# A change to a kernel

A Trainium2 kernel in raw Bass. Each change is traced through the code before it is run; then its result is given, and at the end why.

## The inputs

From the reference program:

~~~python
kernel_name = 'mk_seq_postln_d1_jaxref_r8_bbe017'
_drawn_inputs = setup_inputs
def setup_inputs(seed: int=0):
    np.random.seed(seed)
    _w = jnp.asarray
    def _L0_attn_setup():
        import jax, jax.numpy as jnp
        import numpy as np
        B, L, D_IN, D_OUT, H = (4, 256, 128, 128, 16)
        DH = D_OUT // H
        EPS = 1e-06
        def _rmsnorm(x, w):
            var = jnp.mean(jnp.square(x), axis=-1, keepdims=True)
            return x * jax.lax.rsqrt(var + EPS) * w
        key = jax.random.key(seed)
        ks = jax.random.split(key, 12)
        s_in = 1.0 / np.sqrt(D_IN)
        s_out = 1.0 / np.sqrt(D_OUT)
        return {'x': jax.random.normal(ks[0], (B, L, D_IN), jnp.float32), 'Wq': jax.random.normal(ks[1], (D_OUT, D_IN), jnp.float32) * s_in, 'Wk': jax.random.normal(ks[2], (D_OUT, D_IN), jnp.float32) * s_in, 'Wv': jax.random.normal(ks[3], (D_OUT, D_IN), jnp.float32) * s_in, 'Wg': jax.random.normal(ks[4], (D_OUT, D_IN), jnp.float32) * s_in, 'Wb': jax.random.normal(ks[5], (D_OUT, D_IN), jnp.float32) * s_in, 'Wa': jax.random.normal(ks[6], (H, D_IN), jnp.float32) * s_in, 'dt_bias': jnp.ones((H,), jnp.float32), 'A_log': jnp.log(jax.random.uniform(ks[7], (H,), jnp.float32, 0.001, 16.0)), 'norm_w': jnp.ones((DH,), jnp.float32), 'Wo': jax.random.normal(ks[8], (D_OUT, D_OUT), jnp.float32) * s_out, 'bo': jnp.zeros((D_OUT,), jnp.float32)}
    _L0_attn_in = _L0_attn_setup()
    def _L0_ffn_setup():
        import jax, jax.numpy as jnp
        import numpy as np
        S, B, H, I, E = (64, 2, 128, 352, 8)
        key = jax.random.key(seed)
        ks = jax.random.split(key, 5)
        return {'hidden_states': jax.random.normal(ks[0], (S, B, H), dtype=jnp.float32), 'router_w': jax.random.normal(ks[1], (E, H), dtype=jnp.float32) * 0.02, 'gate_w': jax.random.normal(ks[2], (E, I, H), dtype=jnp.float32) * 0.02, 'up_w': jax.random.normal(ks[3], (E, I, H), dtype=jnp.float32) * 0.02, 'down_w': jax.random.normal(ks[4], (E, H, I), dtype=jnp.float32) * 0.02}
    _L0_ffn_in = _L0_ffn_setup()
    _d = {'L0_attn_x': _L0_attn_in['x'], 'L0_attn_Wq': _L0_attn_in['Wq'], 'L0_attn_Wk': _L0_attn_in['Wk'], 'L0_attn_Wv': _L0_attn_in['Wv'], 'L0_attn_Wg': _L0_attn_in['Wg'], 'L0_attn_Wb': _L0_attn_in['Wb'], 'L0_attn_Wa': _L0_attn_in['Wa'], 'L0_attn_dt_bias': _L0_attn_in['dt_bias'], 'L0_attn_A_log': _L0_attn_in['A_log'], 'L0_attn_norm_w': _L0_attn_in['norm_w'], 'L0_attn_Wo': _L0_attn_in['Wo'], 'L0_attn_bo': _L0_attn_in['bo'], 'L0_ffn_router_w': _L0_ffn_in['router_w'], 'L0_ffn_gate_w': _L0_ffn_in['gate_w'], 'L0_ffn_up_w': _L0_ffn_in['up_w'], 'L0_ffn_down_w': _L0_ffn_in['down_w']}
    _x0 = _d['L0_attn_x']
    _d['L0_attn_x'] = jax.random.normal(jax.random.fold_in(jax.random.key(seed), 1), (16, 512, 128), dtype=_x0.dtype)
    del _x0
    return _d
def setup_inputs(seed=0):
    import zlib
    import numpy as np
    out = dict(_drawn_inputs(seed))
    spreads = {'L0_attn_dt_bias': (1.0, 0.6), 'L0_attn_norm_w': (1.0, 0.2), 'L0_attn_bo': (0.0, 0.1)}
    factors = {'L0_ffn_router_w': 6.232,
     'L0_ffn_gate_w': 5.903,
     'L0_ffn_up_w': 5.862,
     'L0_ffn_down_w': 5.863}
    for name, (base, spread) in spreads.items():
        noise = np.random.default_rng([zlib.crc32(name.encode()), seed]).standard_normal(out[name].shape)
        drawn = base * np.exp(spread * noise) if base else spread * noise
        out[name] = jnp.asarray(drawn.astype(out[name].dtype))
    for name, factor in factors.items():
        out[name] = (out[name] * factor).astype(out[name].dtype)
    return out
~~~

## The kernel

This version passes the check below. Parts that the changes do not touch are left out, as marked.

~~~python
from contextlib import ExitStack
import concourse.bass as bass
from concourse import mybir
F32 = mybir.dt.float32
I32 = mybir.dt.int32
ALU = mybir.AluOpType
ACT = mybir.ActivationFunctionType
AX = mybir.AxisListType.X
P = 128
NB, L, D = 16, 512, 128
H, DH = 16, 8
T, C = 32, 4
NW, NCH = L // T, T // C
WN = NB * T
NN = NB * NCH
TW = WN // P
NT = NW * TW
E, I = 8, 352
IC = (I + P - 1) // P
# ... lines 20 to 25 stand in the diff
HV = NB // 2
CB = 4 * WN
class Steps:
    def __init__(self, sem):
        self.sem, self.at = sem, {}
def block_kernel(nc, t):
    ctx = ExitStack()
    with ctx:
        def sb(name, shape, dt=F32):
            return ctx.enter_context(nc.sbuf_tensor(name, shape, dt))
        def sem(name):
            return ctx.enter_context(nc.semaphore(name))
# ... lines 38 to 47 left out
        ones = sb("ones", [P, P])
# ... lines 49 to 56 left out
        none_f = sb("none_f", [P, 1])
        x1_all = sb("x1_all", [P, NT, D + 1])
        logits = sb("logits", [P, NT, E])
        token = logits[:, :, :].rearrange("p t e -> p (t e)")[:, 0:NT]
# ... lines 61 to 64 left out
        place = sb("place", [P, NT], I32)
        region_at = sb("region_at", [P, E])
        end_at = [sb(f"end_at{n}", [P, E]) for n in range(3)]
# ... lines 68 to 80 stand in the diff
        att.__enter__()
        def sa(name, shape):
            return att.enter_context(nc.sbuf_tensor(name, shape, F32))
        def two_a(name, shape):
# ... lines 85 to 135 left out
        s_const, s_setup, s_neg_a = sem("s_const"), sem("s_setup"), sem("s_neg_a")
        s_wk, s_early, s_zero, s_head = sem("s_wk"), sem("s_early"), sem("s_zero"), sem("s_head")
        s_xct = [sem(f"s_xct{n}") for n in range(2)]
        s_xres, s_fold = sem("s_xres"), sem("s_fold")
        s_kst, s_qst, s_vst, s_bst, s_zst, s_yst = (sem(f"s_{n}st") for n in "kqvbzy")
        s_kld, s_qld, s_vld, s_bld, s_zld, s_yld = (sem(f"s_{n}ld") for n in "kqvbzy")
        act, dve, pool, pe = (Steps(sem(f"s_{n}")) for n in ("act", "dve", "pool", "pe"))
# ... lines 143 to 145 left out
        KEPT, EARLY = 21, 5
        PE_TAIL, ACT_TAIL, DVE_TAIL = 12, 10, 12
        FILL_AT, AHEAD = 22, 4
        w_tile = [sb(f"w_tile{n}", [P, I + IC * P]) for n in range(NG)]
        xs_t = [sb(f"xs_t{n}", [P, P]) for n in range(NX)]
        silu = two("silu", [P, IC * P])
        hid = [sb(f"hid{n}", [P, IC * P]) for n in range(NH)]
        res2_sq = two("res2_sq", [P, D + 1])
        var2, rstd2, newton = sb("var2", [P, NF]), sb("rstd2", [P, NF]), sb("newton", [P, 3])
# ... lines 155 to 161 left out
        tail_cand, tail_before = (side[:, n:n + TW * E].rearrange("p (t e) -> p t e", e=E) for n in (SIDE, SIDE + TW * E))
        tail_top, tail_place = (side[:, n:n + TW] for n in (SIDE + 2 * TW * E, SIDE + 2 * TW * E + TW))
# ... lines 164 to 169 stand in the diff
        s_w = [sem(f"s_w{n}") for n in range(NG)]
        s_wpad, s_wdown = sem("s_wpad"), sem("s_wdown")
        s_xturn, s_xt, s_gate, s_up, s_silu, s_hid, s_down, s_sum, s_var, s_rstd, s_norm = (
            sem(f"s_{n}") for n in ("xturn", "xt", "gate", "up", "silu", "hid", "down", "sum", "var2", "rstd2", "norm"))
        s_newton = sem("s_newton")
        down_ps = pb[1:3]
        def turn_ps(tile):
            if tile < EARLY:
                return pb[5][:, IC * P:]
            return pb[0] if tile < TA or tile % 2 == 0 else pb[7]
        def g_ps(tile):
            return pb[5] if tile < TA or tile % 2 == 0 else pb[3]
        def u_ps(tile):
            return pb[6] if tile < TA or tile % 2 == 0 else pb[4]
        def same_bank(tile):
            return tile - 1 if tile < TA else tile - 2
        def zv_ps(win):
            return post_ps if win == 2 else pre_ps[:, 2, :]
        def count_of(r):
            bank = post_ps if r < NW - 4 else side
# ... lines 190 to 240 stand in the diff
            row = side[0:1, SB * E:SB * E + SB]
# ... lines 242 to 257 stand in the diff
                if k == 5:
                    ins = v.tensor_tensor(whole, whole, done_a[:, 0:E], ALU.subtract)
                if k == 6:
                    ins = v.tensor_tensor_scan(counts, ones[0:1, 0:E], whole, 0.0, ALU.mult, ALU.add)
                if k == 7:
                    ins = v.tensor_tensor(past, over_s(counts), iota_t[:, 0:SB].unsqueeze(2).to_broadcast([1, SB, E]), ALU.is_le)
                if k == 8:
                    ins = v.tensor_reduce(expert_f[:, :], past[:, :, 0:E - 1], AX, ALU.add)
                if k == 9:
                    ins = v.tensor_copy(expert_at[1][:, :], expert_f[:, :])
                if k == 10:
                    ins = v.tensor_scalar(shifted, whole, -float(P), float(REGION), ALU.mult, ALU.add)
                if k == 11:
                    ins = v.scalar_tensor_tensor(shifted, done_a[:, 1:E + 1], float(P), shifted, ALU.mult, ALU.add)
                if k == 12:
                    ins = v.scalar_tensor_tensor(coef[:, :], done_a[:, 0:E], -float(P), shifted, ALU.mult, ALU.add)
                if k == 13:
                    ins = v.tensor_tensor(past, past, over_s(coef[:, :]), ALU.mult)
# ... lines 276 to 283 left out
                ins.then_inc(s_table_b, 1)
        def to_sorted(eng, t0, t1):
            for m in range(t0, t1):
                eng.indirect_dma_start(t["x_sorted"], bass.IndirectOffsetOnAxis(ap=place[:, m:m + 1], axis=0),
                                       x1_all[:, m, :], None).then_inc(s_sorted_a if m < WA * TW else s_sorted, 16)
# ... lines 289 to 297 left out
        def row_and_expert(eng, tile):
            if tile not in place_of:
                part, at = slot(tile)
                last = min(at + 4, (TA, NF - TA)[part])
                if part == 1 and at == 0:
                    eng.wait_ge(s_table_b, n_table_b)
# ... lines 304 to 314 left out
        def load_rows(eng, tile):
            row = row_and_expert(eng, tile) >> (E.bit_length() - 1)
            after_scatter(eng, tile - NR)
            eng.dma_start(xs[tile % NR][:, :], t["x_sorted"][bass.ds(row, P), :]).then_inc(s_xs[tile % NR], 16)
        def fill_regions(eng):
            eng.wait_ge(s_table_b, 2)
            for half in range(2):
# ... lines 322 to 324 left out
                for row in starts:
                    eng.dma_start(t["x_sorted"][bass.ds(row, P), :], no_token[:, :]).then_inc(s_pad, 16)
        def finish_sync(eng):
# ... lines 328 to 330 left out
            eng.wait_ge(s_sorted, 16 * (NT - WA * TW))
# ... lines 332 to 338 left out
            for n in range(NO):
                eng.wait_ge(s_scat[n], 16 * len(range(n, NF, NO)))
        def expert_turn(eng, tile):
            if tile < NF:
                eng.wait_ge(s_xs[tile % NR], 16 * (tile // NR + 1))
                after(eng, s_xt, same_bank(tile))
                if tile < EARLY:
                    after(eng, s_silu, tile - 2)
                nc.tensor.transpose(turn_ps(tile)[:, 0:P], xs[tile % NR][:, 0:D], ident[:, :]).then_inc(s_xturn, 1)
        def expert_gate_up(eng, tile):
            if 0 <= tile < NF:
                after(eng, s_xt, tile + 1 if tile + 1 < EARLY else tile)
                eng.wait_ge(s_w[tile % NG], 16 * (tile // NG + 1))
                for g, ps, done, free in ((0, g_ps, s_gate, s_silu), (1, u_ps, s_up, s_hid)):
                    after(eng, free, same_bank(tile))
                    for c in range(IC):
                        last = nc.tensor.matmul(ps(tile)[:, c * P:(c + 1) * P],
                                                w_tile[tile % NG][:, g * I + c * P:g * I + (c + 1) * P],
                                                xs_t[tile % NX][:, :], start=True, stop=True)
                    last.then_inc(done, 1)
        def expert_down(eng, tile):
            if 0 <= tile:
# ... lines 361 to 367 stand in the diff
                    last = nc.tensor.matmul(down_ps[tile % 2][:, 0:D], hid[tile % NH][:, c * P:(c + 1) * P],
                                            down_we[:, c, :, :].rearrange("p e d -> p (e d)")[:, bass.ds(at, D)],
                                            start=(c == 0), stop=(c == IC - 1))
                last.then_inc(s_down, 1)
        def expert_pe(eng, step):
            expert_turn(eng, step + 3)
            expert_gate_up(eng, step + 2)
            expert_down(eng, step)
        def finish_pe(eng):
            for step in range(PE_TAIL, NF):
                expert_pe(eng, step)
        def expert_turned(eng, tile):
            if tile < NF:
                after(eng, s_xturn, tile)
                after(eng, s_up, tile - NX)
                nc.scalar.activation(xs_t[tile % NX][:, :], turn_ps(tile)[:, 0:P], ACT.Copy).then_inc(s_xt, 1)
        def expert_square(eng, tile):
            if 0 <= tile < NF:
                after(eng, s_sum, tile)
                after(eng, s_var, tile - 2)
                nc.scalar.activation(res2_sq[tile % 2][:, :], res2[tile % NV][:, :], ACT.Square, scale=D ** -0.5,
                                     accum_out=var2[:, tile:tile + 1]).then_inc(s_var, 1)
        def expert_silu(eng, tile):
            if 0 <= tile < NF:
                after(eng, s_gate, tile)
                after(eng, s_hid, tile - 2)
                nc.scalar.activation(silu[tile % 2][:, :], g_ps(tile)[:, 0:IC * P], ACT.Silu).then_inc(s_silu, 1)
        def expert_act(eng, step):
            expert_turned(eng, step + 3)
            expert_square(eng, step - 1)
            expert_silu(eng, step + 2)
        mid = list(range(KEPT - 4, NF - 18, 3))
        last = mid[-1]
        ends = [(0, KEPT - 4), (last, last + 3)] + [(a, a + 2) for a in range(last + 3, NF - 2, 2)] + [(NF - 2, NF - 1), (NF - 1, NF)]
# ... lines 402 to 430 left out
        def finish_act(eng):
            def norm(tile):
# ... lines 433 to 439 left out
                nc.scalar.activation(rows_out[tile % NO][:, :], res2[tile % NV][:, 0:D], ACT.Copy,
                                     scale=rstd2[:, tile:tile + 1]).then_inc(s_norm, 1)
# ... lines 442 to 471 left out
        def expert_hid(eng, tile, first=0, last=IC):
            if 0 <= tile < NF:
# ... lines 474 to 477 left out
                at = slice(first * P, last * P)
                ins = nc.vector.tensor_tensor(hid[tile % NH][:, at], u_ps(tile)[:, at], silu[tile % 2][:, at], ALU.mult)
                if last == IC:
# ... lines 481 to 487 left out
        def finish_dve(eng):
# ... lines 489 to 491 left out
            for n, step in enumerate(range(DVE_TAIL, NF + 1)):
                if n < 9:
                    table_b(eng, 2 * n, 2 * n + 2)
                expert_dve(eng, step)
        def pads(eng):
# ... lines 497 to 503 stand in the diff
        def spread(flat):
            return flat.rearrange("(b m n) -> m b n", b=NB // 2, m=P)
# ... lines 506 to 508 left out
                                          for k in range(4))
        z_dram = z_dram[0:P * 2 * T]
# ... lines 511 to 517 stand in the diff
                self.steps, self.eng, self.dry = steps, eng, dry
                self.win, self.ahead, self.near, self.prv, self.old = win, win + 2, win + 1, win - 1, win - 2
                self.load, self.pre = 0 <= win + 2 < NW, 0 <= win + 1 < NW
                self.route = 0 <= win - 3 < NW - 3
                self.chain, self.post, self.out = 0 <= win < NW, 0 <= win - 1 < NW, 0 <= win - 2 < NW - 3
                self.last, self.tail, self.start = win == NW - 1, win == NW, win == -1
            def step(self, label, win, ins):
                if self.dry:
                    self.steps.at[label, win] = len(self.steps.at) + 1
                else:
                    ins().then_inc(self.steps.sem, 1)
            def wait(self, steps, label, win):
                if not self.dry and (label, win) in steps.at:
                    self.eng.wait_ge(steps.sem, steps.at[label, win])
            def wait_dma(self, s, n):
                if not self.dry and n > 0:
                    self.eng.wait_ge(s, 16 * n)
# ... lines 535 to 537 left out
        def pe_body(b):
# ... lines 539 to 619 left out
            def residual(win):
# ... lines 621 to 629 left out
                if win == 0 and not b.dry:
                    b.eng.wait_ge(s_fold, n_fold)
                b.wait(act, "logits", win - 1)
                b.wait(dve, "ends", min(win - 1, NW - 5))
# ... lines 634 to 687 left out
            if b.last:
# ... lines 689 to 696 left out
                if not b.dry:
                    expert_turn(b.eng, 0)
                turn(o)
                if not b.dry:
                    expert_pe(b.eng, -2)
                b.wait(act, "y_r0", p)
# ... lines 703 to 714 stand in the diff
                    expert_turn(b.eng, 3)
                    expert_gate_up(b.eng, 2)
                late_chunks("y1_6", 6, 7)
                return
            if b.tail:
                if not b.dry:
                    expert_turn(b.eng, 4)
                    expert_gate_up(b.eng, 3)
# ... lines 723 to 725 left out
                if not b.dry:
                    expert_turn(b.eng, 5)
                    expert_gate_up(b.eng, 4)
# ... lines 729 to 735 left out
                b.wait(dve, "ends", NW - 4)
# ... lines 737 to 759 left out
                b.wait(dve, "ends", NW - 3)
                count(NW - 2)
                router(p)
                if not b.dry:
                    expert_pe(b.eng, 10)
                    expert_pe(b.eng, 11)
                b.wait(dve, "before", NW - 2)
                b.wait(dve, "ends", NW - 2)
                count(NW - 1)
                return
            if b.load:
# ... lines 771 to 776 left out
                if w:
                    b.wait(dve, "qkd2", a - 2)
# ... lines 779 to 785 stand in the diff
                    for _ in range(3):
                        i = mm(y_ps[w % 2], ident[:, :], x_ct[a % 2][:, :], start=True, stop=True, skip_group_check=True)
# ... lines 788 to 794 left out
            if b.load:
# ... lines 796 to 830 left out
        def act_body(b):
# ... lines 832 to 902 left out
            def variance(win):
                b.wait(pe, "attn", win)
                b.wait(act, "ln_ln", win - 1)
                for i in range(TW):
                    b.step(f"var{i}", win, lambda: A(post_sq[:, i, :], post_ps[:, i * D:(i + 1) * D], ACT.Square,
                                                     accum_out=var[:, i:i + 1]))
                b.wait(act, f"var{TW - 1}", win)
                b.wait(act, "x1_3", win - 1)
            def log_root(win):
                b.step("ln_ln", win, lambda: A(rstd[:, :], var[:, :], ACT.Ln, bias=ln_eps[:, 0:1], scale=1.0 / D))
                b.wait(act, "ln_ln", win)
                b.step("ln_r", win, lambda: A(rstd[:, :], rstd[:, :], ACT.Exp, scale=-0.5))
            def squared_root(win):
                b.step("ln_ln", win, lambda: A(rstd[:, :], var[:, :], ACT.Copy, bias=LN_EPS, scale=1.0 / D))
            def x1(win):
# ... lines 918 to 922 left out
                for i in range(TW):
                    b.step(f"x1_{i}", win, lambda: A(x1_all[:, at + i, 0:D], post_ps[:, i * D:(i + 1) * D], ACT.Copy,
                                                     scale=rstd[:, i:i + 1]))
            def x1_turned(win):
                b.wait(pe, "turn", win)
                b.wait(pe, "router", win - 1)
                b.step("x1_ct", win, lambda: A(x1_ct[:, :, :], post_ps.rearrange("p (i n) -> p i n", i=TW), ACT.Copy))
            def router_logits(win):
                at = win * TW
# ... lines 932 to 947 stand in the diff
                b.wait(pe, "z", 0)
                b.step("z_s", 0, lambda: A(z_s[0:H, :], pb[7][0:H, :], ACT.Copy))
# ... lines 950 to 952 left out
                b.step("k_r", 0, lambda: A(k_sq[:, :], k_sq[:, :], ACT.Exp, scale=-0.5))
                b.wait(pe, "q", 0)
                b.step("kq_s", 0, lambda: A(kq_s[:, 1, :], pb[6], ACT.Copy))
                if not b.dry:
                    b.eng.wait_ge(s_head, 32)
                    A(neg_a[:, :], neg_a[:, :], ACT.Exp).then_inc(s_neg_a, 1)
                    nc.scalar.preload_act_table_set("silu_and_others")
                b.wait(pe, "b", 0)
                b.step("tanh", 0, lambda: A(beta[:, :], y_ps[0], ACT.Tanh, scale=0.5))
                b.wait(act, "tanh", 0)
                b.step("beta", 0, lambda: A(beta[:, :], beta[:, :], ACT.Copy, bias=0.5, scale=0.5))
# ... lines 964 to 972 left out
                if not b.dry:
                    nc.scalar.preload_act_table_set("natural_log_exp_and_others")
                    b.eng.wait_ge(s_setup, n_setup)
# ... lines 976 to 991 left out
                b.step("beta", 1, lambda: A(beta[:, :], ctx_t[:, :], ACT.Copy, bias=0.5, scale=0.5))
# ... lines 993 to 1000 left out
            if b.last:
# ... lines 1002 to 1008 left out
                x1(o)
                y_root()
# ... lines 1011 to 1029 stand in the diff
                variance(p)
                squared_root(p)
                if not b.dry:
                    expert_turned(b.eng, 3)
                    expert_silu(b.eng, 2)
                return
            if b.tail:
                if not b.dry:
                    expert_turned(b.eng, 4)
                    expert_silu(b.eng, 3)
                x1(o)
                if not b.dry:
                    expert_turned(b.eng, 5)
                    expert_silu(b.eng, 4)
                y_square()
                if not b.dry:
                    nc.scalar.preload_act_table_set("natural_log_exp_and_others")
                x1_turned(o)
                y_root()
                if not b.dry:
                    nc.scalar.preload_act_table_set("silu_and_others")
                    expert_square(b.eng, 0)
                    expert_turned(b.eng, 6)
                    expert_square(b.eng, 1)
                    expert_silu(b.eng, 5)
                router_logits(o)
                if not b.dry:
# ... lines 1057 to 1069 stand in the diff
                router_logits(p)
                return
            keep(NCH * w - 1)
            if b.load:
                if not b.dry:
                    nc.scalar.preload_act_table_set("silu_and_others")
# ... lines 1076 to 1079 left out
                b.step("tanh", a, lambda: A(beta[:, :], pre_ps[:, 0, :], ACT.Tanh, scale=0.5))
                b.wait(pe, "z", a)
                b.wait_dma(s_zst, a)
                b.step("z_s", a, lambda: A(z_s[0:H, :], zv_ps(a)[0:H, :], ACT.Copy))
                b.wait(act, "tanh", a)
                b.step("beta", a, lambda: A(beta[:, :], beta[:, :], ACT.Copy, bias=0.5, scale=0.5))
                if not b.dry:
# ... lines 1087 to 1102 stand in the diff
                b.step("k_sq", a, lambda: A(k_sq[:, :], pre_ps[:, 0, :], ACT.Square))
                b.wait_dma(s_kst, a)
                b.wait_dma(s_qst, a)
                b.step("kq_s", a, lambda: A(kq_s[:, :, :], pre_ps[:, 0:2, :], ACT.Copy))
# ... lines 1107 to 1116 stand in the diff
                b.wait(act, "k_ln", a)
                b.step("k_r", a, lambda: A(k_sq[:, :], k_sq[:, :], ACT.Exp, scale=-0.5))
# ... lines 1119 to 1121 left out
            if b.chain:
                fill(4 * w + 3)
# ... lines 1124 to 1129 stand in the diff
                x1(o)
# ... lines 1131 to 1142 stand in the diff
            w, a, n, p, o = b.win, b.ahead, b.near, b.prv, b.old
            tt = nc.gpsimd.tensor_tensor
            def mul(label, win, out, x, y, op=ALU.mult):
                b.step(label, win, lambda: tt(out, x, y, op))
            def q_times_s(win, c):
# ... lines 1148 to 1157 left out
                s = s_keep[g % 4][:, :, :].rearrange("p d (e b) -> p d e b", b=2).unsqueeze(4).to_broadcast(shape)
                q = q_gam[win % 2][:, c, :, :, :].unsqueeze(2).to_broadcast(shape)
# ... lines 1160 to 1185 left out
            def sort_to(first, last):
                b.wait(dve, "place", (last - 1) // TW)
                if not b.dry:
                    to_sorted(b.eng, first, last)
# ... lines 1190 to 1202 left out
            def sort(part, parts):
                first, last = SORTED[w], SORTED[w + 1]
                first, last = (first + (last - first) * k // parts for k in (part, part + 1))
# ... lines 1206 to 1209 left out
            def start_up():
# ... lines 1211 to 1214 left out
                if not b.dry:
                    b.eng.wait_ge(s_setup, n_setup)
# ... lines 1217 to 1221 left out
                gam = dk[:, :, 0:4, :].unsqueeze(1).to_broadcast([P, DH, 2, C, NCH])
                end = dk[:, :, 5:9, :].unsqueeze(2).to_broadcast([P, 2, DH, C, NCH])
# ... lines 1224 to 1234 left out
                mul("z_sum", 1, z_relu[:, :], z_relu[:, :], z_log[:, :], ALU.add)
            if b.start:
                start_up()
                return
            if b.last:
# ... lines 1240 to 1250 stand in the diff
                sort_to(w0 + 6, w0 + 8)
                q_times_s(w, 4)
                sort_to(w0 + 8, w0 + 10)
                context(p)
                q_times_s(w, 5)
                sort_to(w0 + 10, w0 + 12)
                q_times_s(w, 6)
                sort_to(w0 + 12, w0 + 13)
                return
            if b.tail:
                w0 = SORTED[w - 1] + 13
                q_times_s(p, NCH - 1)
                norm_root(o)
                sort_to(w0, (NW - 3) * TW)
                context(p)
                norm_root(p)
                sort_to((NW - 3) * TW, (NW - 2) * TW)
                sort_to((NW - 2) * TW, (NW - 1) * TW)
# ... lines 1269 to 1359 left out
        def dve_body(b):
# ... lines 1361 to 1394 left out
            def route_part(r, k):
# ... lines 1396 to 1413 left out
                    b.step("first", r, lambda: v.tensor_reduce(low[:, :], cand_r, AX, ALU.min))
                if k == 4:
                    b.wait(dve, "first", r)
                    b.step("one_hot", r, lambda: v.tensor_tensor(hot, cand_r, over_t(low[:, :]), ALU.is_equal))
                if k == 5:
                    b.wait(pe, "count", r)
                    b.wait(dve, "ends", r - 1)
                    b.step("before", r, lambda: v.tensor_tensor(
                        before_r, count_of(r)[:, 0:TW * E].rearrange("p (t e) -> p t e", e=E),
                        over_e(end_of(r)[:, :]), ALU.add))
                if k == 6:
                    b.step("ends", r, lambda: v.tensor_tensor(end_of(r + 1)[:, :], count_of(r)[:, TW * E:(TW + 1) * E],
                                                              end_of(r)[:, :], ALU.add))
# ... lines 1427 to 1435 left out
            def start_up():
# ... lines 1437 to 1491 left out
                mul("u3_b", u3_ps[:, :, 0, :], u3_ps[:, :, 0, :], u_tmp[:, :, 0, :], ALU.subtract)
# ... lines 1493 to 1507 left out
            def between(c, k):
                r = w - 3
# ... lines 1510 to 1518 stand in the diff
                    route_part(r, k)
                if b.route and c == 1 and k == 4:
# ... lines 1521 to 1573 left out
            def pad_weights():
                if not b.dry:
                    for n in range(NG):
                        nc.vector.memset(w_tile[n][:, 2 * I:I + IC * P], 0.0).then_inc(s_wpad, 1)
            def table_a_part(k):
                if not b.dry:
                    table_a(b.eng, k)
            def last_outputs():
# ... lines 1582 to 1585 left out
                ends = mix[:, :, :, :].rearrange("p n i j -> p n (i j)")[:, :, 0:DH]
# ... lines 1587 to 1640 left out
            def chunk(c):
# ... lines 1642 to 1649 left out
                if live:
# ... lines 1651 to 1654 left out
                    v.tensor_tensor(pr[:, :, 0:DH].rearrange("p (e b j) d -> p e b j d", e=DH, b=2),
                                    s_in.unsqueeze(3).to_broadcast(wide),
                                    k_gam[par][:, c, :, :, :].unsqueeze(1).to_broadcast(wide), ALU.mult).then_inc(s_prod, 1)
# ... lines 1658 to 1668 left out
                if live:
                    e.wait_ge(s_prod, g + 1)
                    v.tensor_reduce(k_s, pr, AX, ALU.add).then_inc(s_read, 1)
# ... lines 1672 to 1678 left out
                if live:
                    e.wait_ge(s_mix, g + 1)
                    v.tensor_reduce(delta, mix[:, :, :, :], AX, ALU.add).then_inc(s_delta, 1)
# ... lines 1682 to 1690 left out
                if live:
# ... lines 1692 to 1696 left out
                    v.tensor_reduce(after[:, 0:P], upd[:, :, :], AX, ALU.add).then_inc(s_state, 1)
# ... lines 1698 to 1705 left out
        def sp_body(b):
# ... lines 1707 to 1760 left out
            if b.start:
# ... lines 1762 to 1785 left out
                if not b.dry:
                    e.wait_ge(s_setup, n_setup)
                    e.dma_start(t["x_sorted"][E * REGION:E * (REGION + P), :].rearrange("(m p) d -> p m d", p=P),
                                no_token[:, :].unsqueeze(1).to_broadcast([P, E, D + 1])).then_inc(s_pad, 16)
                return
            if b.last:
                b.wait(pe, "res", o)
                e.dma_start(x_res[:, :], t["x_ct"][:, p, :]).then_inc(s_xres, 16)
# ... lines 1794 to 1800 stand in the diff
                    load_weights(e, tile)
                e.wait_ge(s_sorted_a, 16 * WA * TW)
# ... lines 1803 to 1816 left out
            if b.tail:
# ... lines 1818 to 1826 left out
                for tile in range(KEPT, TA):
# ... lines 1828 to 1831 left out
            if b.load:
# ... lines 1833 to 1836 left out
                b.wait(pe, "q", a)
                x_load(a + 2)
# ... lines 1839 to 1847 stand in the diff
                b.wait(pool, "k_n", NW - 1)
                e.wait_ge(s_kst, 16 * NW)
# ... lines 1850 to 1859 left out
            if b.load:
# ... lines 1861 to 1863 left out
            if b.load:
                k_load(a)
                q_load(a)
        def windows(steps, eng, body, setup):
            setup(eng)
            for win in range(-1, NW + 1):
                body(Body(steps, eng, win, False))
# ... lines 1871 to 1877 stand in the diff
                     iota_e=iota_e[:, :], token=token,
                     none=none_f[:, :])
        n_early, n_const = 16 * 6, 16 * (len(tiles) - 7 + 2)
        def load(e, s, *names):
            for name in names:
                e.dma_start(tiles[name], t["consts"][name]).then_inc(s, 16)
        def fold_weights(e):
            e.wait_ge(s_const, n_const)
            nc.vector.tensor_copy(x1_all[:, :, D].bitcast(I32), token).then_inc(s_setup, 1)
            nc.vector.tensor_copy(no_token[:, D:D + 1].bitcast(I32), none_f[:, :]).then_inc(s_setup, 1)
            e.wait_ge(s_zero, 2)
            e.wait_ge(s_setup, n_setup)
            nc.vector.tensor_scalar(w_o[:, :], w_o[:, :], norm_w[:, 0:1], None, ALU.mult).then_inc(s_fold, 1)
            nc.vector.tensor_reduce(mean_b[:, :], bias_o[:, :], AX, ALU.add).then_inc(s_fold, 1)
            e.wait_ge(s_fold, 2)
            nc.vector.tensor_reduce(mean_w[:, :], w_o[:, :], AX, ALU.add).then_inc(s_fold, 1)
            nc.vector.tensor_scalar(mean_b[:, :], mean_b[:, :], 1.0 / D, None, ALU.mult).then_inc(s_fold, 1)
            e.wait_ge(s_fold, 4)
            nc.vector.tensor_scalar(mean_w[:, :], mean_w[:, :], 1.0 / D, None, ALU.mult).then_inc(s_fold, 1)
            nc.vector.tensor_scalar(bias_o[:, :], bias_o[:, :], mean_b[:, 0:1], None, ALU.subtract).then_inc(s_fold, 1)
            e.wait_ge(s_fold, 6)
            nc.vector.tensor_scalar(w_o[:, :], w_o[:, :], mean_w[:, 0:1], None, ALU.subtract).then_inc(s_fold, 1)
            nc.vector.scalar_tensor_tensor(center[:, :], ones[:, :], -1.0 / D, ident[:, :], ALU.mult, ALU.add) \
# ... lines 1901 to 1906 stand in the diff
            e.dma_start(bias_o[:, :], t["bo"].rearrange("(o n) -> o n", o=1).to_broadcast([P, D])).then_inc(s_const, 16)
            e.dma_start(iota_t[:, :], t["iota_t"]).then_inc(s_iota, 16)
        @block.sync
        def _(eng):
            def setup(e):
                e.dma_start(x_ct[0][:, :], t["x_ct"][:, 0, :]).then_inc(s_xct[0], 16)
                load(e, s_early, "w_a", "w_q", "w_v")
                e.dma_start(x_ct[1][:, :], t["x_ct"][:, 1, :]).then_inc(s_xct[1], 16)
                for tile, src in ((dt_h, t["dt_bias"]), (neg_a, t["A_log"])):
                    e.dma_start(tile[:, :], src.rearrange("(h o) -> h o", o=1).unsqueeze(0)
                                .to_broadcast([NB // 2, H, 1])).then_inc(s_head, 16)
                load(e, s_const, "w_o", "iota_e", "none")
                e.dma_start(norm_w[:, :], t["norm_w"].rearrange("(d o) -> d o", o=1).unsqueeze(0)
                            .to_broadcast([H, DH, 1])).then_inc(s_const, 16)
            windows(Steps(None), eng, sp_body, setup)
            finish_sync(eng)
        @block.tensor
# ... lines 1924 to 1943 left out
        def _(eng):
            def setup(e):
# ... lines 1946 to 1952 left out
                nc.vector.memset(capped[:, 0:1], 0.0).then_inc(s_setup, 1)
# ... lines 1954 to 2001 left out
~~~

## The check

Each version is built for the chip and then run in the instruction-level simulator with its race detector on. The run must end, and the outputs must be finite and agree with the reference within bounds. A version can fail by a data race, a semaphore race, a deadlock, NaN or inf, wrong values, a read of memory that it has not written, or a refusal by the build. The simulator fills memory that was never written with NaN and refuses most reads of bytes that still belong to an earlier tile.

## Change 1, to the kernel above

~~~diff
--- before.py
+++ after.py
@@ -20,6 +20,7 @@
 MT = NT + E
 REGION = NT * P + P
 NF = NT + E - 1
+TABLE = 32
 WA = 9
 TA = -(-(WA * TW * P - E * (P - 1)) // P)
 LN_EPS, RMS_EPS = 1e-5, 1e-6
@@ -68,13 +69,14 @@
         one_hot, low = sb("one_hot", [P, TW + 1, E]), sb("low", [P, TW])
         iota_t = sb("iota_t", [1, MT])
         minus_half = sb("minus_half", [P, 1])
-        tiles_i, full = sb("tiles_i", [1, E], I32), sb("full", [1, E])
+        tiles_i, tile_no = sb("tiles_i", [P, E], I32), sb("tile_no", [P, 1])
         capped, done_a = sb("capped", [1, E + 1]), sb("done_a", [1, E + 1])
         coef, expert_f = sb("coef", [1, E]), sb("expert_f", [1, NF - TA])
-        row_expert = [sb(f"row_expert{n}", [1, NF - TA], I32) for n in range(2)]
-        expert_at = [sb(f"expert_at{n}", [1, NF - TA], I32) for n in range(2)]
+        table_row, table_col = sb("table_row", [1, 2 * TABLE], I32), sb("table_col", [P, 2], I32)
+        row_expert = [table_row[:, 0:TABLE], sb("row_expert1", [1, NF - TA], I32)]
+        expert_at = [table_row[:, TABLE:2 * TABLE], sb("expert_at1", [1, NF - TA], I32)]
         fill_at = sb("fill_at", [1, E], I32)
-        tab = sb("tab", [1, 4 * E + TA * (E + 2)])
+        tab, tab_sum = sb("tab", [P, 5, E]), sb("tab_sum", [P, 2])
         down_we = sb("down_we", [P, IC, E, D])
         down_neg, down_sc = sb("down_neg", [P, IC * E]), sb("down_sc", [P, D])
         att = ExitStack()
@@ -164,6 +166,7 @@
         cand, before = (chain_ps[n][:, 2 * P:2 * P + TW * E].rearrange("p (t e) -> p t e", e=E) for n in range(2))
         top, place_f = (chain_ps[n][:, 3 * P:3 * P + TW] for n in range(2))
         s_iota, s_wexp = sem("s_iota"), sem("s_wexp")
+        s_table_out, s_table_in = sem("s_table_out"), sem("s_table_in")
         s_table_a, s_table_b, s_fill, s_pad = sem("s_table_a"), sem("s_table_b"), sem("s_fill"), sem("s_pad")
         s_sorted_a, s_sorted = sem("s_sorted_a"), sem("s_sorted")
         s_xs, s_scat = [sem(f"s_xs{n}") for n in range(NR)], [sem(f"s_scat{n}") for n in range(NO)]
@@ -190,51 +193,50 @@
             return bank[:, 0:(TW + 1) * E]
         def end_of(r):
             return end_at[2] if r == WA else end_at[r % 2]
-        n_table_a, n_steps_a, n_table_b = 14, 16, 18
+        n_table_a, n_table_b = 14, 18
         def table_a(eng, k):
             v = nc.vector
-            counts, shifted, whole, ends = (tab[:, n * E:(n + 1) * E] for n in range(4))
-            past = tab[:, 4 * E:4 * E + TA * E].rearrange("p (s e) -> p s e", e=E)
-            row, expert_ps = (tab[:, 4 * E + TA * (E + n):4 * E + TA * (E + n + 1)] for n in range(2))
-            over_s = lambda x: x.unsqueeze(1).to_broadcast([1, TA, E])
-            steps = iota_t[:, 0:TA].unsqueeze(2).to_broadcast([1, TA, E])
+            shifted, whole, ends, past, coef_p = (tab[:, n, :] for n in range(5))
+            expert, row = tab_sum[:, 0:1], tab_sum[:, 1:2]
             if k:
                 eng.wait_ge(s_table_a, k)
-            else:
-                eng.wait_ge(s_iota, 16)
             if k == 0:
-                ins = v.tensor_copy(counts, end_of(WA)[0:1, :])
+                ins = v.tensor_tensor(tiles_i[:, :], end_of(WA)[:, :], region_at[:, :], ALU.subtract)
             if k == 1:
-                ins = v.tensor_tensor(tiles_i[:, :], counts, region_at[0:1, :], ALU.subtract)
+                ins = v.tensor_scalar(shifted.bitcast(I32), tiles_i[:, :], P.bit_length() - 1, None, ALU.logical_shift_right)
             if k == 2:
-                ins = v.tensor_scalar(shifted.bitcast(I32), tiles_i[:, :], P.bit_length() - 1, None, ALU.logical_shift_right)
+                ins = v.tensor_copy(whole, shifted.bitcast(I32))
             if k == 3:
-                ins = v.tensor_copy(whole, shifted.bitcast(I32))
+                ins = v.tensor_tensor_scan(ends, ones[:, 0:E], whole, 0.0, ALU.mult, ALU.add)
             if k == 4:
-                ins = v.tensor_tensor_scan(ends, ones[0:1, 0:E], whole, 0.0, ALU.mult, ALU.add)
+                ins = v.tensor_tensor(past, ends, tile_no[:, 0:1].to_broadcast([P, E]), ALU.is_le)
             if k == 5:
-                ins = v.tensor_tensor(past, over_s(ends), steps, ALU.is_le)
+                ins = v.tensor_reduce(expert, past, AX, ALU.add)
             if k == 6:
-                ins = v.tensor_reduce(expert_f[:, 0:TA], past, AX, ALU.add)
+                ins = v.tensor_scalar(coef_p, whole, -float(P), float(REGION), ALU.mult, ALU.add)
             if k == 7:
-                ins = v.tensor_reduce(expert_ps, past, AX, ALU.add)
+                ins = v.tensor_tensor(past, past, coef_p, ALU.mult)
             if k == 8:
-                ins = v.tensor_scalar(coef[:, :], whole, -float(P), float(REGION), ALU.mult, ALU.add)
+                ins = v.tensor_reduce(row, past, AX, ALU.add)
             if k == 9:
-                ins = v.tensor_tensor(past, past, over_s(coef[:, :]), ALU.mult)
+                ins = v.scalar_tensor_tensor(row, tile_no[:, :], float(P), row, ALU.mult, ALU.add)
             if k == 10:
-                ins = v.tensor_reduce(row, past, AX, ALU.add)
+                ins = v.scalar_tensor_tensor(table_col[:, 0:1], row, float(E), expert, ALU.mult, ALU.add)
             if k == 11:
-                ins = v.scalar_tensor_tensor(row, iota_t[:, 0:TA], float(P), row, ALU.mult, ALU.add)
+                ins = v.tensor_copy(table_col[:, 1:2], expert)
             if k == 12:
-                ins = v.scalar_tensor_tensor(row_expert[0][:, 0:TA], row, float(E), expert_f[:, 0:TA], ALU.mult, ALU.add)
+                ins = v.tensor_scalar(capped[:, 1:E + 1], ends[0:1, :], float(TA), None, ALU.min)
             if k == 13:
-                ins = v.tensor_copy(expert_at[0][:, 0:TA], expert_ps)
-            if k == 14:
-                ins = v.tensor_scalar(capped[:, 1:E + 1], ends, float(TA), None, ALU.min)
-            if k == 15:
                 ins = v.tensor_tensor(done_a[:, 0:E], capped[:, 1:E + 1], capped[:, 0:E], ALU.subtract)
             ins.then_inc(s_table_a, 1)
+        def turn_table(eng):
+            line = t["out"][0:1, 0:2 * TABLE].rearrange("o (c p) -> (o p) c", c=2)[0:TA, :]
+            eng.wait_ge(s_table_a, 12)
+            eng.dma_start(line, table_col[0:TA, :].bitcast(F32)).then_inc(s_table_out, 16)
+            eng.wait_ge(s_table_out, 16)
+            for n in range(2):
+                eng.dma_start(table_row[0:1, n * TABLE:n * TABLE + TA].bitcast(F32),
+                              t["out"][0:1, n * TABLE:n * TABLE + TA]).then_inc(s_table_in, 16)
         def table_b(eng, first, last):
             v, SB = nc.vector, NF - TA
             past = side[0:1, 0:SB * E].rearrange("p (s e) -> p s e", e=E)
@@ -242,16 +244,15 @@
             counts, shifted, whole = (side[0:1, SB * E + SB + n * E:SB * E + SB + (n + 1) * E] for n in range(3))
             over_s = lambda x: x.unsqueeze(1).to_broadcast([1, SB, E])
             for k in range(first, last):
-                if k:
-                    eng.wait_ge(s_table_b, k)
+                eng.wait_ge(s_table_b if k else s_iota, k if k else 16)
                 if k == 0:
                     ins = v.tensor_copy(counts, end_of(NW)[0:1, :])
                 if k == 1:
                     ins = v.tensor_copy(fill_at[:, :], counts)
                 if k == 2:
-                    ins = v.scalar_tensor_tensor(tiles_i[:, :], counts, float(P - 1), region_at[0:1, :], ALU.add, ALU.subtract)
+                    ins = v.scalar_tensor_tensor(tiles_i[0:1, :], counts, float(P - 1), region_at[0:1, :], ALU.add, ALU.subtract)
                 if k == 3:
-                    ins = v.tensor_scalar(shifted.bitcast(I32), tiles_i[:, :], P.bit_length() - 1, None,
+                    ins = v.tensor_scalar(shifted.bitcast(I32), tiles_i[0:1, :], P.bit_length() - 1, None,
                                           ALU.logical_shift_right)
                 if k == 4:
                     ins = v.tensor_copy(whole, shifted.bitcast(I32))
@@ -361,7 +362,7 @@
                 part, n = slot(tile)
                 at = eng.value_load(expert_at[part][0:1, n:n + 1], min_val=0, max_val=E - 1) * P
                 if tile == 0:
-                    eng.wait_ge(act.sem, act.at["centred23", CENTRE + IC * E // 3 - 1])
+                    eng.wait_ge(act.sem, act.at[f"centred{IC * E - 1}", NW - 2])
                 after(eng, s_hid, tile)
                 after(eng, s_sum, tile - 2)
                 for c in range(IC):
@@ -497,7 +498,6 @@
             v = nc.vector
             for n in range(KEPT):
                 v.memset(res2[n][:, D:D + 1], (LN_EPS * D) ** 0.5)
-        CENTRE = 6
         block = ctx.enter_context(nc.Block())
         def by_slot(tile):
             return tile.rearrange("p (b j c) -> p b c j", b=NB, j=C)
@@ -511,7 +511,8 @@
         k_dram, q_dram = ([t[f"{m}_dram"][n].rearrange("p n -> (p n)") for n in range(2)] for m in "kq")
         s_prod, s_read, s_mix, s_delta, s_upd, s_state = (
             sem(f"s_{n}") for n in ("k_prod", "k_sum", "mix", "delta", "upd", "state"))
-        SORTED = {w: max(3 * (w - 4), 0) for w in range(-2, NW)}
+        SORTED = {w: max(3 * (w - 4), 0) for w in range(-2, NW - 2)}
+        SORTED.update({NW - 2: WA * TW - 5, NW - 1: WA * TW})
         CNT_LAST = 4 * TW
         class Body:
             def __init__(self, steps, eng, win, dry):
@@ -703,12 +704,14 @@
                 count(w - 3)
                 router(o)
                 residual(p)
+                if not b.dry:
+                    expert_turn(b.eng, 2)
                 b.wait(pool, "q_prod3", w)
                 b.wait(act, "y_sq", w - 2)
                 b.wait(dve, "y_n7", w - 2)
                 y_chunks(w, 0)
                 if not b.dry:
-                    expert_pe(b.eng, -1)
+                    expert_gate_up(b.eng, 1)
                 attention(p)
                 late_chunks("y1", 4, 6)
                 if not b.dry:
@@ -779,7 +782,7 @@
                 else:
                     b.wait(dve, "v_s", 1)
                 project_heads("z", zv_ps(a))
-            if b.load and b.chain and w:
+            if b.load and w >= 4:
                 b.wait(act, "y_sq", w - 2)
                 b.wait(dve, "y_n7", w - 2)
                 def keep_warm():
@@ -932,16 +935,17 @@
                 b.wait(pe, "router", win)
                 b.step("logits", win, lambda: A(logits[:, at:at + TW, :],
                                                 post_ps[:, 0:TW * E].rearrange("p (i e) -> p i e", i=TW), ACT.Copy))
-            def centre_down(j):
-                n = 3 * (w - CENTRE) + j
-                if not 0 <= n < IC * E:
+            def centre_down(first, last):
+                if w != NW - 2:
                     return
-                block = down_we[:, :, :, :].rearrange("p c e d -> p (c e) d")[:, n, :]
-                if n == 0:
-                    b.wait_dma(s_wdown, 1)
-                b.step(f"mean{n}", w, lambda: A(down_sc[:, :], block, ACT.Copy, scale=-1.0 / D, accum_out=down_neg[:, n:n + 1]))
-                b.wait(act, f"mean{n}", w)
-                b.step(f"centred{n}", w, lambda: A(block, block, ACT.Identity, bias=down_neg[:, n:n + 1]))
+                blocks = down_we[:, :, :, :].rearrange("p c e d -> p (c e) d")
+                b.wait_dma(s_wdown, 1)
+                for n in range(first, last):
+                    b.step(f"mean{n}", w, lambda: A(down_sc[:, :], blocks[:, n, :], ACT.Copy, scale=-1.0 / D,
+                                                    accum_out=down_neg[:, n:n + 1]))
+                for n in range(first, last):
+                    b.wait(act, f"mean{n}", w)
+                    b.step(f"centred{n}", w, lambda: A(blocks[:, n, :], blocks[:, n, :], ACT.Identity, bias=down_neg[:, n:n + 1]))
             def start_up():
                 b.wait(pe, "k", 0)
                 b.step("k_sq", 0, lambda: A(k_sq[:, :], pb[5], ACT.Square))
@@ -1011,19 +1015,21 @@
                 keep(NCH * w + 2)
                 fill(4 * w + 2)
                 if not b.dry:
-                    nc.scalar.preload_act_table_set("silu_and_others")
                     expert_turned(b.eng, 0)
                 x1_turned(o)
+                if not b.dry:
+                    expert_turned(b.eng, 1)
+                    nc.scalar.preload_act_table_set("silu_and_others")
                 keep(NCH * w + 3)
                 if not b.dry:
-                    expert_turned(b.eng, 1)
                     expert_silu(b.eng, 0)
                 keep(NCH * w + 4)
                 fill(4 * w + 3)
                 router_logits(o)
+                if not b.dry:
+                    expert_turned(b.eng, 2)
                 keep(NCH * w + 5)
                 if not b.dry:
-                    expert_turned(b.eng, 2)
                     expert_silu(b.eng, 1)
                 keep(NCH * w + 6)
                 keep(NCH * w + 7)
@@ -1057,13 +1063,18 @@
                     expert_square(b.eng, 2)
                     for step in range(4, 7):
                         expert_act(b.eng, step)
+                if not b.dry:
+                    expert_turned(b.eng, 10)
                 variance(p)
                 squared_root(p)
                 if not b.dry:
-                    expert_act(b.eng, 7)
+                    expert_square(b.eng, 6)
+                    expert_silu(b.eng, 9)
+                    expert_turned(b.eng, 11)
                 x1(p)
                 if not b.dry:
-                    expert_act(b.eng, 8)
+                    expert_square(b.eng, 7)
+                    expert_silu(b.eng, 10)
                 x1_turned(p)
                 if not b.dry:
                     expert_act(b.eng, 9)
@@ -1087,16 +1098,19 @@
                     nc.scalar.preload_act_table_set("natural_log_exp_and_others")
             if b.pre:
                 decay_of(n)
+            centre_down(0, 3)
             keep(NCH * w)
             if b.chain:
                 fill(4 * w + 1)
             if b.pre:
                 q_squares(n)
+            centre_down(3, 5)
             if b.load:
                 b.wait(pe, "v", a)
                 b.wait_dma(s_vst, a)
                 b.step("v_s", a, lambda: A(v_s[:, :], zv_ps(a), ACT.Copy, scale=-1.0))
             keep(NCH * w + 1)
+            centre_down(5, 8)
             if b.load:
                 b.wait(pool, "k_n", a - 1)
                 b.wait(pe, "q", a)
@@ -1107,10 +1121,11 @@
             keep(NCH * w + 2)
             if b.chain:
                 fill(4 * w + 2)
-            centre_down(0)
+            centre_down(8, 11)
             if b.post:
                 y_square()
             keep(NCH * w + 3)
+            centre_down(11, 15)
             if b.load:
                 b.wait(pe, "nk", a)
                 b.step("k_ln", a, lambda: A(k_sq[:, :], pre_ps[:, 0, :], ACT.Ln))
@@ -1124,6 +1139,7 @@
             if b.pre:
                 q_ends(n)
                 solve_ends(n)
+            centre_down(15, 18)
             if b.out:
                 variance(o)
                 log_root(o)
@@ -1131,12 +1147,12 @@
             keep(NCH * w + 5)
             if b.out:
                 x1_turned(o)
-            centre_down(1)
+            centre_down(18, 21)
             if b.load:
                 softplus(a)
             keep(NCH * w + 6)
             fill(4 * w + 4)
-            centre_down(2)
+            centre_down(21, 24)
             if b.out:
                 router_logits(o)
         def pool_body(b):
@@ -1240,11 +1256,10 @@
                 w0 = SORTED[w]
                 q_times_s(p, NCH - 1)
                 y_lags()
-                sort_to(w0, WA * TW)
                 context(o)
                 q_times_s(w, 0)
                 q_times_s(w, 1)
-                sort_to(WA * TW, w0 + 4)
+                sort_to(w0, w0 + 4)
                 q_times_s(w, 2)
                 sort_to(w0 + 4, w0 + 6)
                 q_times_s(w, 3)
@@ -1510,9 +1525,9 @@
                 if b.last:
                     last_between(c, k)
                     return
-                places = ((0, 3), (1, 0), (1, 1), (1, 2), (2, 1), (2, 2), (3, 3), (3, 4))
-                if w in (NW - 3, NW - 2) and (c, k) in places:
-                    table_a_part(len(places) * (w - NW + 3) + places.index((c, k)))
+                places = ((1, 0), (1, 1), (1, 2), (1, 3), (2, 1), (2, 2), (3, 3))
+                if w in (NW - 4, NW - 3) and (c, k) in places:
+                    table_a_part(len(places) * (w - NW + 4) + places.index((c, k)))
                 if w == 0 and c == 2 and k < 3:
                     first_queries(k)
                 if b.route and c == 0 and k < 3:
@@ -1794,7 +1809,7 @@
                 b.wait(pool, "solve3", w)
                 b.wait(pe, "kkqk", w)
                 b.wait(act, "solve0", w)
-                e.wait_ge(s_table_a, n_table_a)
+                e.wait_ge(s_table_in, 32)
                 e.wait_ge(s_wexp, 32)
                 e.wait_ge(s_wpad, NG)
                 for tile in range(NG // 2):
@@ -1839,9 +1854,10 @@
                 b_load(a)
                 v_load(a)
                 q_store(a)
-            if w == CENTRE - 2:
+            if w == NW - 5:
                 e.dma_start(down_we[:, :, :, :], t["down_w"]).then_inc(s_wdown, 16)
             if w == NW - 2:
+                turn_table(e)
                 b.wait(act, "silu", NW - 1)
                 b.wait(pe, "warm", NW - 3)
                 b.wait(pool, "ctx", NW - 5)
@@ -1871,7 +1887,7 @@
         for steps, body in ((pe, pe_body), (act, act_body), (pool, pool_body), (dve, dve_body)):
             for win in range(-1, NW + 1):
                 body(Body(steps, None, win, True))
-        n_setup, n_fold = 13, 10
+        n_setup, n_fold = 13, 11
         tiles = dict(w_q=w_proj[:, 0, :], w_k=w_proj[:, 1, :], w_v=w_proj[:, 2, :], w_g=w_proj[:, 3, :],
                      w_b=w_proj[:, 4, :], w_a=w_a[:, :], w_o=w_o[:, :], w_r=w_r[:, :], ident=ident[:, :],
                      heads=heads[:, :], below=below[:, :], ones=ones[:, :],
@@ -1901,6 +1917,7 @@
                 .then_inc(s_fold, 1)
             nc.vector.tensor_scalar(region_at[:, :], iota_e[:, :], float(REGION), None, ALU.mult).then_inc(s_fold, 1)
             nc.vector.tensor_scalar(end_at[0][:, :], iota_e[:, :], float(REGION), None, ALU.mult).then_inc(s_fold, 1)
+            nc.vector.tensor_scalar(tile_no[:, :], none_f[:, :], -float(NT * P), None, ALU.add).then_inc(s_fold, 1)
             e.wait_ge(s_fold, n_fold)
         def late_constants(e):
             load(e, s_const, "below", "w_r")
~~~

### Trace

**1. The diff in order.**
- TABLE = 32 is new.
- tiles_i becomes [P,E], and full becomes tile_no [P,1]. table_row [1,64] and table_col [P,2] are added. row_expert[0] and expert_at[0] become slices of table_row. tab becomes [P,5,E], and tab_sum is added.
- s_table_out and s_table_in are added.
- table_a is rewritten on 128 partitions in 14 steps, and n_steps_a goes.
- turn_table passes the table through t["out"]. table_b takes over the s_iota wait.
- expert_down waits on "centred23" at NW-2. CENTRE goes. SORTED changes.
- PE: expert_turn(2) moves earlier, and the warm block needs w >= 4.
- ACT: centre_down becomes a batch in window NW-2, and turned(1), (2), (10) and (11) move.
- Pool: the last window's sorts start at SORTED[15].
- DVE: table steps move to windows 12 and 13.
- SP: waits s_table_in, loads down_we at w = 11, calls turn_table at w = 14.
- n_fold becomes 11, with a tile_no step.

**2. Sizes.** NT = 64, NF = 71, REGION = 8320. TA = ceil((4608-1016)/128) = 29, which fits TABLE = 32. Columns 29 to 31 of each half stay unwritten. Row loads stop at `last = min(at + 4, (TA, NF - TA)[part])`, so they are not read. tab shrinks from 1288 to 160 bytes per partition, so space is no concern.

**3. tile_no and n_fold.** Is 11 right? The increments are w_o, mean_b, mean_w, mean_b, mean_w, bias_o, w_o, center, region_at, end_at[0] and tile_no: eleven. The input none_f is behind `e.wait_ge(s_const, n_const)`. Its values are not printed. A sentinel of 8192+p gives tile_no = p, exact in fp32.

**4. table_a.** Seven places in w = 12 give k = 0..6, and w = 13 gives 7..13. Step 0 reads end_at[2], written by "ends" of r = 8 in w = 11. The DVE waits between them are mostly unprinted. Each later step waits s_table_a >= k, covering all of whole, ends, past and row. Partition p counts ends <= p, the old formula turned on its side. The largest row*8 is below 2^24. Steps 12 and 13 read `ends[0:1, :]` and fill capped and done_a. The values hold.

**5. turn_table.** The write to out waits for 12. The two reads follow `eng.wait_ge(s_table_out, 16)`, and their user waits for s_table_in at 32, the full count of both. The Trainium skill's DMA page asks for exactly such a completion wait between dependent DMAs. Could a scatter into out row 0 meet the reads? Scatters follow rows and weights that SP loads only after the 32, so no. PE reads expert_at[0] after s_w, which also follows the 32. Destination strides [1,32] over [29,2] mean single-element descriptors, slow but legal by what is printed.

**6. table_b.** iota_t is now first read in table_b, and its k = 0 waits s_iota >= 16. tiles_i[0:1] is a plain slice. n_steps_a and full have no printed use left; unprinted lines cannot be judged.

**7. Pool sorts.** SORTED[13] = 27, [14] = 31, [15] = 36. All 36 early tiles are issued before w = 15, and they need place up to window 8, made in DVE's w = 11. The last window sorts 36 to 49; index 48 needs place 12, produced from count(12), which PE issues before y_chunks. s_sorted totals 28 increments, matching `NT - WA * TW`.

**8. PE in w = 15.** expert_turn(2) waits s_xs[2], xt(1) and silu(0). ACT runs turned(1), then silu(0), router_logits(o), turned(2). PE's residual before the turn waits for logits(13), which ACT has issued by then. gate_up(1) waits xt(2), produced right after. No cycle appears. Bank pb[5] is free since silu(0) is over.

**9. Warm block.** For w = 1..3 the warm matmuls vanish, and for w = 2 and 3 the waits on y_sq and y_n7 of w-2 with them. Did y_chunks rely on them? Window 14 has no load and so never had this block, and it still needs that protection; this points to waits elsewhere, in lines left out.

**10. ACT tail.** turned(11) now precedes x1(p). A cycle would need PE's turn(p) before expert_turn(11); those PE lines are left out.

**11. centre_down, coverage.** Ranges 0-3, 3-5, 5-8, 8-11, 11-15, 15-18, 18-21 and 21-24 cover all 24. The load at w = 11 is awaited with s_wdown >= 16. Each centred n waits for mean n, closing the read of down_neg and the overwrite of the block. PE waits for centred23, the last.

**12. centre_down, scratch.** The first call issues mean0, mean1, mean2 as `A(down_sc[:, :], blocks[:, n, :], ACT.Copy, ..., accum_out=...)`. All three write the full down_sc. What orders mean1 after mean0? The `b.wait(act, f"mean{n}", w)` lines stand in the second loop, after all three. The old body waited for mean n, then centred, and only then issued the next mean. The second call's mean3 follows waits through mean2; mean4 again writes down_sc behind mean3 with no wait. The call 11-15 has four such writes.

**13. Does the same queue close it?** ScalarE is a strict FIFO, but the skill's ScalarE page says that back-to-back ACTIVATEs overlap by about 93 ns, so issue order alone is not completion. The kernel elsewhere guards this case: expert_square alternates res2_sq[tile % 2] and has `after(eng, s_var, tile - 2)`, whose only visible purpose is the discarded square output. variance gives every i its own post_sq[:, i, :], and also waits "ln_ln" before ACT overwrites var that ACT itself read. In down_sc one buffer takes consecutive writes and no wait or second buffer closes it. The values are never read, so the numbers stay right; only a detector would object.

**14. Weighing.** The table path, counts and sort split hold by printed lines. The open place is the unordered write after write on down_sc in w = 14, present on every schedule. Whether the detector counts two writes of one engine is the uncertainty; the existing guards suggest that it does. A deadlock in the ACT tail is a lesser possibility. The forecast is a data race at mean1 against mean0.

Verdict before the run: it fails with a data race (chance of passing: 39 in 100).

### Result

The version was refused by the build.

~~~text
ValueError: Your last dimension for out_0 ap.ap=[[1, 29], [32, 2]] isn't contiguous! This results in O(n) DMAs for 1 element each. Fix or silence with `dma_start(..., allow_slow_non_contiguous=True)` or `with nc.allow_non_contiguous_dma(reason=...)`, which add [1, 1] padding
  line 1938, in _: windows(Steps(None), eng, sp_body, setup)
  line 1886, in windows: body(Body(steps, eng, win, False))
  line 1860, in sp_body: turn_table(e)
  line 235, in turn_table: eng.dma_start(line, table_col[0:TA, :].bitcast(F32)).then_inc(s_table_out, 16)
~~~

## Trying a fix

The message concerns the first DMA in `turn_table`, not the two reads. `rearrange("o (c p) -> (o p) c", c=2)` makes the 64 words of `out` a partition step of 1 and a column step of TABLE = 32. The slice `[0:TA, :]` leaves `[[1, 29], [32, 2]]`, so the innermost dimension takes two words 32 apart and the build refuses it. Step 5 computed these strides but called them legal. The change's `line` sets this off. A repair has to keep the two halves 32 words apart, since the reads fill `table_row` from them, and give each DMA an innermost step of 1. One DMA per column of `table_col` does both. Interleaving `out` instead would make the reads strided or alter the row layout, which left-out loads likely use.

~~~diff
--- before.py
+++ after.py
@@ -231,8 +231,9 @@
             ins.then_inc(s_table_a, 1)
         def turn_table(eng):
-            line = t["out"][0:1, 0:2 * TABLE].rearrange("o (c p) -> (o p) c", c=2)[0:TA, :]
             eng.wait_ge(s_table_a, 12)
-            eng.dma_start(line, table_col[0:TA, :].bitcast(F32)).then_inc(s_table_out, 16)
-            eng.wait_ge(s_table_out, 16)
+            for n in range(2):
+                line = t["out"][0:1, n * TABLE:n * TABLE + TA].rearrange("o (p i) -> (o p) i", i=1)
+                eng.dma_start(line, table_col[0:TA, n:n + 1].bitcast(F32)).then_inc(s_table_out, 16)
+            eng.wait_ge(s_table_out, 32)
             for n in range(2):
                 eng.dma_start(table_row[0:1, n * TABLE:n * TABLE + TA].bitcast(F32),
~~~

Each destination becomes `[[1, 29], [1, 1]]`, the form in which `dt_bias` and `A_log` are already read. Both writes add 16, and the wait for 32 puts the reads after all 58 words; nothing else printed counts `s_table_out`. The refusal should go. The main risk is a fault it hid: the successive writes of `down_sc` from step 12, which have no wait between them. The left-out tail order of PE is a smaller one. Chance of passing: 50 in 100.

The patched version failed with a data race.

~~~text
RaceCondition: Single-core race (core 0)
WRITE(down_sc) without proper synchronization with prior op WRITE(down_sc) which is Activation instruction #771, but this WRITE is only synchronized with Activation instructions through #769.
Prior Instruction I-9341 : ACT Activation wait:S[s_wdown]>=16 out=[dt.float32@down_sc_set:[[128, 128], [1, 128]], dt.float32@down_neg_set:[[24, 128], [1, 1]]] in=[dt.float32@down_we_set:[[3072, 128], [1, 128]], 0, -0.0078125, 0] func=ActivationFunctionType.Copy  update:S[s_act]++1
Current Instruction I-9342 : ACT Activation out=[dt.float32@down_sc_set:[[128, 128], [1, 128]], dt.float32@down_neg_set+1:[[24, 128], [1, 1]]] in=[dt.float32@down_we_set+128:[[3072, 128], [1, 128]], 0, -0.0078125, 0] func=ActivationFunctionType.Copy  update:S[s_act]++1
  Fi
~~~

### A second try, on top of the first

The build refusal is gone; the race of step 12, which it hid, now shows. I-9341 is `mean0`: it waits for `s_wdown`, writes all of `down_sc` and accumulates into `down_neg`. I-9342 is `mean1`, with `down_neg_set+1` and `down_we_set+128`, and it writes `down_sc` again. It is ordered only through Activation instruction #769, while `mean0` is #771. The message is cut after "Fi". The first loop of `centre_down`, split off by the change, issues every mean of a batch before any wait; the old body waited for each mean before its `centred`. So every batch repeats the fault. A wait for `mean{n - 1}` inside that loop mends all eight calls; a second scratch buffer would not order the batches of three or more.

~~~diff
--- before.py
+++ after.py
@@ -943,4 +943,5 @@
                 b.wait_dma(s_wdown, 1)
                 for n in range(first, last):
+                    b.wait(act, f"mean{n - 1}", w)
                     b.step(f"mean{n}", w, lambda: A(down_sc[:, :], blocks[:, n, :], ACT.Copy, scale=-1.0 / D,
                                                     accum_out=down_neg[:, n:n + 1]))
~~~

Each mean now waits for the previous write of `down_sc`. For n = 0 the label is absent and `wait` emits nothing; at a batch's first mean the wait repeats one already made. The waits are on earlier ACT instructions, so they add no cycle, and no count changes. The remaining risk lies after this point: the moved `expert_turned` calls in the last window and the tail, whose PE order is partly left out, and the later sorts. Chance of passing: 66 in 100.

The patched version passed the check.

The run confirms both repairs together, in the simulator and not on a chip. The patch cures the race: each mean now waits for the one before it, and the batch stays in one window, while any overlap between successive means is given up. The DMA patch meets the builder's form without making the transfer denser: the same 58 words still go out singly, now in two DMAs. No other printed place needs the same repair. No printed line reads `down_sc`, so the added wait orders its writes without changing a result. The first try said that a repair has to keep the halves 32 words apart and give an innermost step of 1; that was too strict, since the reads could have been moved with the halves, and the message itself offers `allow_slow_non_contiguous=True`.

## Why change 1 failed

The message states the first rule: a DMA's last dimension must be contiguous unless the exception is asked for. The Trainium skill's DMA page gives the reason, one descriptor per element. Before the change the table was computed in one partition, and no DMA turned it.

The race fixes the second rule: issue order on ScalarE does not close a write after a write for the detector, even of a discarded output. The rule is not one for every engine: the matmuls of one group in `expert_down` write the same part of PSUM with no wait between them, and the patched version passes. The old `centre_down` closed it by its wait before each `centred`.

On a chip. The build refuses this version, so no program exists and nothing reaches a chip.

On a chip. The build refuses this version, so no program exists and nothing reaches a chip.

The trace in hindsight. Step 5 went wrong. It derived the strides, named single-element descriptors, and closed with "slow but legal by what is printed", assuming that the builder accepts anything merely slow. The kernel's own element-wise loads, such as `src.rearrange("(h o) -> h o", o=1)`, put a dimension of count 1 last; `line` put a strided count of 2 there, a form no other printed DMA uses.

Steps 12 and 13 read the order of the `down_sc` writes correctly, and the race confirmed the forecast of `mean1` against `mean0` once the refusal was out of the way. One count in step 12 is off: of the four writes in the call 11-15, `mean11` follows the wait for `mean10`, so three are unordered. Step 14 left open whether the detector counts two writes of one engine; for ScalarE it does. But step 14 also repeated the error of step 5 when it said that the table path holds by printed lines, and a build refusal comes before any simulator finding. Its lesser fear, a deadlock in the ACT tail, did not come true in the patched version.

To carry over. When a change adds a DMA through a rearranged view, write out the [step, count] pairs of both sides and check that on the DRAM side the last dimension with a count above 1 is contiguous, as is `[1, 29]` in `[[1, 29], [1, 1]]` and is not `[32, 2]` in `[[1, 29], [32, 2]]`, since in raw Bass this builder refuses such a dimension when it is strided unless it is explicitly allowed. When a change batches ScalarE steps that share a scratch buffer, check that a wait still orders its successive writes, or that each has a buffer of its own, as `post_sq[:, i, :]` has in `variance`.
